# A change to a kernel

A Trainium2 kernel in raw Bass. Each change is traced through the code before it is run; then its result is given, and at the end why.

## The inputs

The reference program's inputs, by name, type and shape:

~~~text
x: float32 [6250, 256]
src: int32 [106250]
dst: int32 [106250]
edge_attr_64: float32 [106250, 64]
L0_gnn_W: float32 [256, 256]
L0_gnn_A: float32 [1, 576]
L1_gnn_W_in: float32 [256, 256]
L1_gnn_b_in: float32 [256]
L1_gnn_W_agg: float32 [3, 256, 256]
L1_gnn_W_self: float32 [3, 256, 256]
L1_gnn_b_hid: float32 [3, 256]
L1_gnn_W_out: float32 [256, 256]
L1_gnn_b_out: float32 [256]
L2_gnn_W_f: float32 [128, 256]
L2_gnn_W_b: float32 [128, 256]
L2_gnn_bias_param: float32 [256]
L3_gnn_W: float32 [256, 256]
~~~

## The kernel

This version passes the check below. Parts that the changes do not touch are left out, as marked.

~~~python
import concourse.bass as bass
from concourse import mybir
# ... lines 3 to 8 stand in the diff
AX = mybir.AxisListType
P = 128
N_NODES = 6250
N_EDGES = 106250
F = 256
E_DIM = 64
NT = -(-N_NODES // P)
NPAD = NT * P
LAST = N_NODES - (NT - 1) * P
J = 8
GE = P * J
NG = -(-N_EDGES // GE)
S = NG * J
EPAD = NG * GE
TAIL = N_EDGES - (NG - 1) * GE
PAD_NODE = NPAD - 1
BIG = 2.0 ** 126
H = F // 2
W0 = F + 4
C_ONE, C_SRC = F, F + 1
EPS = 1e-5
ALPHA = 0.2
def copy(eng, out, in_):
    return eng.tensor_scalar(out, in_, 1.0, None, ALU.mult)
def row_on_all(row):
    return row.rearrange("(a n) -> a n", a=1).to_broadcast([P, row.shape[0]])
def is_int(t, least):
    return isinstance(t, int) and t >= least
class Chain:
    def __init__(self, eng, sem, base=0):
        self.eng, self.sem, self.base, self.n = eng, sem, base, 0
    def __call__(self, ins):
        self.n += 1
        ins.then_inc(self.sem, 1)
        self.eng.wait_ge(self.sem, self.base + self.n)
class Kernel:
    def __init__(self, nc, ctx, ins, out):
        self.nc, self.ctx, self.ins, self.out = nc, ctx, ins, out
        self.scopes = {}
        sb, dram = self.sb, self.dram
        self.rec_by_dst = dram("rec_by_dst", [EPAD, 2], I32)
        self.rec_by_src = dram("rec_by_src", [EPAD, 2], I32)
        self.key_row = dram("key_row", [EPAD], I32)
# ... lines 52 to 55 left out
        self.bounds = sb("bounds", [1, 2, 2, NG], I32)
        self.ident = sb("ident", [P, P], FP32)
        self.ones = sb("ones", [P, P], FP32)
        self.before = sb("before", [P, P], FP32)
        self.col = sb("col", [P, P], FP32)
        self.node_id = sb("node_id", [P, NT], FP32)
        self.tile_no = sb("tile_no", [P, NT], FP32)
        self.neg_base = sb("neg_base", [P, NT], FP32)
    def sb(self, name, shape, dt):
        return self.ctx.enter_context(self.nc.sbuf_tensor(name, shape, dt))
    def ps(self, name, shape, dt):
        return self.ctx.enter_context(self.nc.psum_tensor(name, shape, dt))
    def sem(self, scope, name):
        if scope not in self.scopes:
            self.scopes[scope] = handles = []
            scope.callback(self.nc.all_engine_barrier)
            scope.callback(self.nc.clear_and_free_semaphores, handles)
        self.scopes[scope].append(self.nc.alloc_semaphore(name))
        return self.scopes[scope][-1]
    def dram(self, name, shape, dt):
        return self.nc.dram_tensor(name, shape, dt, kind="Internal").ap()
    def constants(self):
        nc = self.nc
        with ExitStack() as c:
            filled = self.sem(c, "filled")
            made = self.sem(c, "made")
            ids_made = self.sem(c, "ids_made")
            cast = self.sem(c, "cast")
            iot = c.enter_context(nc.sbuf_tensor("iot", [P, P], I32))
            iob = c.enter_context(nc.sbuf_tensor("iob", [P, NT], I32))
            ion = c.enter_context(nc.sbuf_tensor("ion", [P, NT], I32))
            block = c.enter_context(nc.Block())
            @block.gpsimd
            def _(pool):
                pool.memset(self.ident[:, :], 0.0).then_inc(filled, 1)
                pool.memset(self.ones[:, :], 1.0).then_inc(filled, 1)
                pool.memset(self.before[:, :], 1.0).then_inc(filled, 1)
                pool.iota(iot[:, :], pattern=[[1, P]], base=0, channel_multiplier=0).then_inc(ids_made, 1)
                pool.iota(iob[:, :], pattern=[[-P, NT]], base=0, channel_multiplier=0).then_inc(ids_made, 1)
                pool.iota(ion[:, :], pattern=[[P, NT]], base=0, channel_multiplier=1).then_inc(ids_made, 1)
                pool.wait_ge(filled, 3)
                pool.affine_select(out=self.ident[:, :], in_=self.ident[:, :], compare_op=ALU.not_equal, fill=1.0,
                                   base=0, pattern=[[-1, P]], channel_multiplier=1).then_inc(made, 1)
                pool.affine_select(out=self.before[:, :], in_=self.before[:, :], compare_op=ALU.is_gt, fill=0.0,
                                   base=0, pattern=[[1, P]], channel_multiplier=-1).then_inc(made, 1)
                pool.wait_ge(made, 2)
            @block.vector
            def _(dve):
                dve.wait_ge(ids_made, 3)
                dve.tensor_copy(self.col[:, :], iot[:, :]).then_inc(cast, 1)
                dve.tensor_copy(self.neg_base[:, :], iob[:, :]).then_inc(cast, 1)
                dve.tensor_copy(self.node_id[:, :], ion[:, :]).then_inc(cast, 1)
                dve.tensor_copy(self.tile_no[:, :], iot[:, 0:NT]).then_inc(cast, 1)
                dve.wait_ge(cast, 4)
    def edges(self):
        nc = self.nc
        src, dst = self.ins["src"], self.ins["dst"]
        attr = self.ins["edge_attr_64"]
        attr_full = attr[0:(NG - 1) * GE, :].rearrange("(g p j) d -> g p (j d)", p=P, j=J)
# ... lines 115 to 145 stand in the diff
            def _(sp):
                sp.wait_ge(padded, 1)
                for w, a in enumerate((src, dst)):
                    sp.dma_start(ids[:, w, 0:NG - 1, :],
                                 a[0:first].rearrange("(g p j) -> p g j", p=P, j=J)).then_inc(loaded, 16)
                    sp.dma_start(ids[0:whole, w, NG - 1, :],
                                 a[first:first + whole * J].rearrange("(p j) -> p j", j=J)).then_inc(loaded, 16)
# ... lines 153 to 185 stand in the diff
                step = Chain(dve, steps)
                step(dve.tensor_scalar(tile_i[:, :], ids[:, 0, :, :].rearrange("p g j -> p (g j)"),
# ... lines 188 to 196 stand in the diff
                step(dve.tensor_copy(total[:, :], pc[:, 1, 0:NT]))
                step(dve.tensor_tensor_scan(upto[:, :], ones_s[:, 0:NT], total[:, :], 0.0, ALU.mult, ALU.add))
# ... lines 199 to 233 stand in the diff
        with ExitStack() as c:
            def sb(name, shape, dt):
                return c.enter_context(nc.sbuf_tensor(f"{name}{order}", shape, dt))
            def sem(name):
                return self.sem(c, f"{name}{order}")
            rec = sb("rg_rec", [P, NG, J, 2], I32)
            key = sb("rg_key", [P, NG, J], FP32)
            ext = sb("rg_ext", [P, 2, NG], FP32)
            ext_i = sb("rg_exti", [1, 2, NG], I32)
            ext_t = sb("rg_extt", [NG, 2], FP32)
            pT = c.enter_context(nc.psum_tensor(f"rg_pT{order}", [P, 2, P], FP32))
            pR = c.enter_context(nc.psum_tensor(f"rg_pR{order}", [1, 2, P], FP32))
            got, steps, turned, found = sem("rg_got"), sem("rg_steps"), sem("rg_turned"), sem("rg_found")
            block = c.enter_context(nc.Block())
            @block.sync
            def _(sp):
                sp.dma_start(rec[:, :, :, :].rearrange("p g j c -> p g (j c)"),
                             rec_dram.rearrange("(g p j) c -> p g (j c)", p=P, j=J)).then_inc(got, 16)
            @block.vector
            def _(dve):
                step = Chain(dve, steps)
                dve.wait_ge(got, 16)
                step(dve.tensor_copy(key[:, :, :], rec[:, :, :, 1 - order]))
                step(dve.tensor_reduce(ext[:, 0, :], key[:, :, :], AX.X, ALU.min))
                step(dve.tensor_reduce(ext[:, 1, :], key[:, :, :], AX.X, ALU.max))
                dve.wait_ge(turned, 1)
                step(dve.tensor_reduce(ext_t[:, 0:1], pT[0:NG, 0, :], AX.X, ALU.min))
                step(dve.tensor_reduce(ext_t[:, 1:2], pT[0:NG, 1, :], AX.X, ALU.max))
                step(dve.tensor_scalar(ext_t[:, 1:2], ext_t[:, 1:2], float(P), None, ALU.add))
                dve.wait_ge(turned, 2)
                step(dve.tensor_copy(ext_i[:, :, :], pR[:, :, 0:NG]))
                shift = P.bit_length() - 1
                dve.tensor_scalar(self.bounds[0:1, order, :, :], ext_i[:, :, :], shift, None,
                                  ALU.logical_shift_right).then_inc(found, 1)
                dve.wait_ge(found, 1)
            @block.tensor
            def _(pe):
                pe.wait_ge(steps, 3)
                nc.tensor.transpose(pT[0:NG, 0, :], ext[:, 0, :], self.ident[:, :])
                nc.tensor.transpose(pT[0:NG, 1, :], ext[:, 1, :], self.ident[:, :]).then_inc(turned, 1)
                pe.wait_ge(steps, 6)
                nc.tensor.transpose(pR[:, 0, 0:NG], ext_t[:, 0:1], self.ident[0:NG, 0:NG])
                nc.tensor.transpose(pR[:, 1, 0:NG], ext_t[:, 1:2], self.ident[0:NG, 0:NG]).then_inc(turned, 1)
    def tiles_of_group(self, eng, order, g):
        return (eng.value_load(self.bounds[0:1, order, 0, bass.ds(g, 1)], min_val=0, max_val=NT - 1),
                eng.value_load(self.bounds[0:1, order, 1, bass.ds(g, 1)], min_val=1, max_val=NT))
    def aggregate(self, name, order, table, width, acc, at, zero, count=None):
# ... lines 281 to 283 left out
        R, GS = 4, 2
        SL, LAG = 4, 2
        tw = table.shape[1]
        with ExitStack() as c:
            def sb(nm, shape, dt):
                return c.enter_context(nc.sbuf_tensor(f"{name}_{nm}", shape, dt))
            def sem(nm):
                return self.sem(c, f"{name}_{nm}")
            rec = sb("rec", [P, R, J, 2], I32)
# ... lines 293 to 296 left out
            sums = c.enter_context(nc.psum_tensor(f"{name}_sums", [P, SL * 512], FP32))
            if count is not None:
                members = c.enter_context(nc.psum_tensor(f"{name}_members", [P, SL * 512], FP32))
# ... lines 300 to 304 left out
            hot_ready, sums_ready, steps, zeroed, added = sem("hot_ready"), sem("sums_ready"), sem("steps"), sem("zeroed"), sem("added")
            block = c.enter_context(nc.Block())
            n_zeroed = 2 + (1 if zero else 0) + (2 if count is not None else 0)
            @block.sync
            def _(sp):
                with sp.Fori(0, NG // R) as i:
                    for s in range(R):
                        sp.wait_ge(rec_free, i * R + (s + 1))
                        sp.wait_ge(rec_used, i * R + (s + 1))
                        sp.dma_start(rec[:, s, :, :].rearrange("p j c -> p (j c)"),
                                     recs[bass.ds(i * R + s, 1), :, :].rearrange("g p x -> (g p) x")).then_inc(rec_in[s], 16)
            @block.gpsimd
            def _(pool):
                with pool.Fori(0, NG // R) as i:
                    for s in range(R):
                        q = s % GS
                        pool.wait_ge(rec_in[s], i * 16 + 16)
                        pool.wait_ge(rows_free, i * R + (s + 1))
                        pool.sem_inc(pool_turns, 1)
                        for j in range(J):
                            pool.indirect_dma_start(
                                out=rows[:, q, j, :], out_offset=None, in_=table,
                                in_offset=bass.IndirectOffsetOnAxis(ap=rec[:, s, j, order:order + 1], axis=0),
                            ).then_inc(rows_in[q][j], 16)
            @block.vector
            def _(dve):
                dve.memset(one[:, :], 1.0).then_inc(zeroed, 1)
                dve.memset(sums[:, (SL - LAG) * 512:SL * 512], 0.0).then_inc(zeroed, 1)
                if zero:
                    dve.memset(acc[:, :, at:at + width], 0.0).then_inc(zeroed, 1)
# ... lines 335 to 338 left out
                dve.sem_inc(rec_free, R)
                dve.sem_inc(added, LAG)
                dve.sem_inc(hot_ready, 1)
# ... lines 342 to 350 left out
                def add_old(n, sl, b):
                    cell = acc[:, bass.ds(b, 1), at:at + width].rearrange("p a w -> p (a w)")
                    dve.wait_ge(added, n + LAG)
                    if count is not None:
                        many = count[:, bass.ds(b, 1)]
                        dve.tensor_tensor(many, many, members[:, bass.ds(sl * 512, 1)], ALU.add).then_inc(steps, 1)
                    dve.tensor_tensor(cell, cell, sums[:, bass.ds(sl * 512, width)], ALU.add).then_inc(added, 1)
                K = 2 if count is not None else 1
                with dve.Fori(0, NG // R) as i:
                    for s in range(R):
                        dve.wait_ge(rec_in[s], i * 16 + 16)
                        lo, hi = self.tiles_of_group(dve, order, i * R + s)
                        with dve.Fori(lo, hi) as b:
# ... lines 364 to 368 left out
                            dve.tensor_scalar(krel[:, :], rec[:, s, :, 1 - order], self.neg_base[:, bass.ds(b, 1)],
                                              None, ALU.add).then_inc(steps, 1)
                            dve.wait_ge(steps, n * K + 1)
                            dve.tensor_tensor(hot[:, bass.ds(sl * J, J), :], self.col[:, None, :].to_broadcast([P, J, P]),
                                              krel[:, :, None].to_broadcast([P, J, P]), ALU.is_equal).then_inc(hot_ready, 1)
# ... lines 374 to 382 left out
                        dve.sem_inc(rec_free, 1)
                for r in tiles:
# ... lines 385 to 388 left out
                    if count is not None:
                        dve.sem_inc(steps, 1)
# ... lines 391 to 396 left out
                if count is not None:
                    dve.wait_ge(steps, n * K)
                dve.sem_inc(rec_free, 1)
            @block.tensor
            def _(pe):
                pe.wait_ge(zeroed, n_zeroed)
                pe.sem_inc(rows_free, GS)
                pe.sem_inc(rec_used, R)
                pe.sem_inc(sums_ready, LAG)
# ... lines 406 to 409 left out
                with pe.Fori(0, NG // R) as i:
                    for s in range(R):
                        q = s % GS
                        lo, hi = self.tiles_of_group(pe, order, i * R + s)
                        with pe.Fori(lo, hi) as b:
# ... lines 415 to 418 left out
                            out = sums[:, bass.ds(sl * 512, width)]
                            for j in range(J):
                                pe.wait_ge(rows_in[q][j], (i * (R // GS) + (s // GS + 1)) * 16)
                                hot_j = hot[:, bass.ds(sl * J + j, 1), :].rearrange("p a n -> p (a n)")
                                for part in range(3):
                                    last = nc.tensor.matmul(out, hot_j, rows[:, q, j, part * width:(part + 1) * width],
                                                            start=(j == 0 and part == 0), stop=(j == J - 1 and part == 2))
                                if count is not None:
                                    last = nc.tensor.matmul(members[:, bass.ds(sl * 512, 1)], hot_j, one[:, :],
                                                            start=(j == 0), stop=(j == J - 1))
                            last.then_inc(sums_ready, 1)
# ... lines 430 to 432 left out
                        pe.sem_inc(rows_free, 1)
                        pe.sem_inc(rec_used, 1)
    def attention(self, acc, a_dst, degree):
        nc = self.nc
        table, rec_all, place, logit_e = self.tab_z, self.rec, self.place, self.logit_e
        recs = self.rec_by_dst.rearrange("(g p j) c -> g p (j c)", p=P, j=J)
        R, GS = 4, 2
        with ExitStack() as c:
            def sb(nm, shape, dt):
                return c.enter_context(nc.sbuf_tensor(f"at_{nm}", shape, dt))
            def ps(nm, shape):
                return c.enter_context(nc.psum_tensor(f"at_{nm}", shape, FP32))
            def sem(nm):
                return self.sem(c, f"at_{nm}")
            rec = sb("rec", [P, R, J, 2], I32)
            keys = sb("keys", [P, GS, GE], I32)
            rows = sb("rows", [P, GS, J, W0], FP32)
            moved = sb("moved", [P, GS, J, 2], I32)
            target = sb("target", [P, GS, J], I32)
# ... lines 452 to 466 left out
            keep = sb("keep", [P, 1], FP32)
# ... lines 468 to 478 left out
            copied, zeroed, steps, u_ready, ub_ready = sem("copied"), sem("zeroed"), sem("steps"), sem("u_ready"), sem("ub_ready")
            pen_ready, logit_ready, m_ready, fell_ready = sem("pen_ready"), sem("logit_ready"), sem("m_ready"), sem("fell_ready")
# ... lines 481 to 483 left out
            block = c.enter_context(nc.Block())
# ... lines 485 to 488 left out
            def _(sp):
                with sp.Fori(0, NG // R) as i:
                    for s in range(R):
                        q = s % GS
                        sp.wait_ge(rec_free, i * R + (s + 1))
                        sp.dma_start(rec[:, s, :, :].rearrange("p j c -> p (j c)"),
                                     recs[bass.ds(i * R + s, 1), :, :].rearrange("g p x -> (g p) x")).then_inc(rec_in[s], 16)
                        sp.wait_ge(keys_free, i * R + (s + 1))
                        sp.dma_start(keys[:, q, :],
                                     self.key_row.rearrange("(g e) -> g e", e=GE)[bass.ds(i * R + s, 1), :]
                                     .to_broadcast([P, GE])).then_inc(keys_in[q], 16)
            @block.gpsimd
            def _(pool):
                def scatter(g, q, reused):
                    if reused is not None:
                        pool.wait_ge(sent[q], reused)
                    pool.tensor_copy(moved[:, q, :, :], rec_all[:, bass.ds(g, 1), :, :].rearrange("p g j c -> p (g j) c")
                                     ).then_inc(copied, 1)
                    pool.tensor_copy(target[:, q, :], place[:, bass.ds(g * J, J)]).then_inc(copied, 1)
                    pool.wait_ge(copied, g * 2 + 2)
                    pool.sem_inc(pool_turns, 1)
# ... lines 510 to 514 left out
                def gather(g, s, q, rec_at):
                    pool.wait_ge(rec_in[s], rec_at)
                    pool.wait_ge(rows_free, g + 1)
                    pool.sem_inc(pool_turns, 1)
# ... lines 519 to 526 left out
                with pool.Fori(1, NG // R) as i:
# ... lines 528 to 533 left out
            def _(dve):
# ... lines 535 to 541 left out
                dve.sem_inc(rec_free, R)
                dve.sem_inc(keys_free, GS)
                dve.sem_inc(logit_ready, 1)
                dve.sem_inc(leaky_ready, 1)
                dve.sem_inc(added, 1)
# ... lines 547 to 552 left out
                def add_last(sl, b):
                    cell = acc[:, bass.ds(b, 1), 0:F].rearrange("p a w -> p (a w)")
                    return dve.scalar_tensor_tensor(cell, cell, keep_old[:, :], sums[:, bass.ds((1 - sl) * 512, F)],
                                                    ALU.mult, ALU.add)
                with dve.Fori(0, NG // R) as i:
                    for s in range(R):
# ... lines 559 to 562 left out
                        dve.tensor_tensor(u[:, :], rows[:, q, :, C_SRC],
                                          logit_e[:, bass.ds(g, 1), :].rearrange("p g j -> p (g j)"), ALU.add).then_inc(u_ready, 1)
                        dve.wait_ge(u_ready, g + 1)
                        dve.wait_ge(keys_in[q], (i * (R // GS) + (s // GS + 1)) * 16)
                        lo, hi = limits(dve, g)
                        with dve.Fori(lo, hi) as b:
# ... lines 569 to 574 left out
                            dve.wait_ge(logit_ready, n + 1)
                            dve.tensor_scalar(pen[:, :, :], keys[:, q, :].rearrange("p (e j) -> p j e", j=J),
                                              self.node_id[:, at_b], -BIG, ALU.not_equal, ALU.mult).then_inc(pen_ready, 1)
# ... lines 578 to 580 left out
                            dve.sem_inc(dve_turns, 1)
                            dve.tensor_tensor_reduce(out=logit[:, :, :], in0=u_on_nodes[:, :, :], in1=pen[:, :, :], scale=1.0,
                                                     scalar=-BIG, op0=ALU.add, op1=ALU.max,
                                                     accum_out=tmax[:, :]).then_inc(logit_ready, 1)
                            dve.wait_ge(logit_ready, n + 2)
# ... lines 586 to 588 left out
                            dve.tensor_scalar(mneg[:, :], mnew[:, :], -1.0, None, ALU.mult).then_inc(m_ready, 1)
# ... lines 590 to 594 left out
                            dve.scalar_tensor_tensor(leaky[:, :, :], shifted[:, :, :], ALPHA, shifted[:, :, :],
                                                     ALU.mult, ALU.max).then_inc(leaky_ready, 1)
                            dve.wait_ge(sums_ready, n + 1)
                            add_last(sl, b_last).then_inc(added, 1)
                            for half in range(2):
                                dve.wait_ge(turned, n * 2 + half + 1)
# ... lines 601 to 613 left out
                        dve.sem_inc(rec_free, 1)
                        dve.sem_inc(keys_free, 1)
# ... lines 616 to 621 left out
                dve.sem_inc(dve_turns, 1)
            @block.scalar
            def _(act):
                act.sem_inc(shifted_ready, 1)
                act.sem_inc(w_ready, 1)
                act.sem_inc(counted, 1)
                npair = act.alloc_register("at_act_pairs")
                act.reg_mov(npair, 0)
                with act.Fori(0, NG) as g:
                    lo, hi = limits(act, g)
                    with act.Fori(lo, hi) as b:
                        n = act.snap(npair)
                        act.wait_ge(logit_ready, n + 2)
# ... lines 635 to 642 left out
                        act.activation(keep[:, :], fell[:, :], ACT.Exp).then_inc(keep_ready, 1)
# ... lines 644 to 648 left out
            def _(pe):
                pe.wait_ge(zeroed, 6)
                pe.sem_inc(rows_free, GS)
                pe.sem_inc(sums_ready, 1)
# ... lines 653 to 656 left out
                with pe.Fori(0, NG // R) as i:
                    for s in range(R):
                        q = s % GS
                        g = i * R + s
                        lo, hi = limits(pe, g)
                        pe.wait_ge(rows_in[q], (i * (R // GS) + (s // GS + 1)) * (16 * J))
                        pe.wait_ge(u_ready, g + 1)
                        for j in range(J):
                            last = nc.tensor.transpose(u_on_nodes[:, j, :], u[:, j:j + 1].to_broadcast([P, P]), self.ident[:, :])
                        last.then_inc(ub_ready, 1)
                        with pe.Fori(lo, hi) as b:
# ... lines 668 to 670 left out
                            for j in range(J):
                                last = nc.tensor.transpose(w_turned[:, j, :], w[:, j, :], self.ident[:, :])
# ... lines 673 to 675 left out
                            for j in range(J):
                                if j % (J // 2) == 0:
                                    pe.wait_ge(w_e_ready, n * 2 + (j // (J // 2) + 1))
                                last = nc.tensor.matmul(sums[:, bass.ds(sl * 512, F)], w_e[:, j, :], rows[:, q, j, 0:F],
# ... lines 680 to 685 left out
    def product(self, name, terms, vectors, finish, finish_steps, prepare=None, prepare_steps=0, bufs=(), stores=()):
        nc = self.nc
        nk = len(terms)
        with ExitStack() as c:
            def sb(nm, shape, dt):
                return c.enter_context(nc.sbuf_tensor(f"{name}_{nm}", shape, dt))
            def sem(nm):
                return self.sem(c, f"{name}_{nm}")
# ... lines 694 to 706 left out
            pT = c.enter_context(nc.psum_tensor(f"{name}_pT", [P, 2, 4, P], FP32))
            pY = c.enter_context(nc.psum_tensor(f"{name}_pY", [P, 2, 512], FP32))
            loaded, prepared, fetched, turned, xT_ready = sem("loaded"), sem("prepared"), sem("fetched"), sem("turned"), sem("xT_ready")
# ... lines 710 to 721 left out
            def _(sp):
                for dst, src in loads:
                    sp.dma_start(dst, src).then_inc(loaded, 16)
                def body(t, s, used):
                    sp.wait_ge(finished, t + 1)
                    for rows, part in stores:
                        sp.dma_start(rows.rearrange("(b p) f -> b p f", p=P)[bass.ds(t, 1), :, :]
                                     .rearrange("b p f -> (b p) f"), part(buf, s)).then_inc(stored[s], 16)
                if stores:
                    over_tiles(sp, body)
                    for s in range(2):
                        sp.wait_ge(stored[s], 16 * len(stores) * ((NT + 1 - s) // 2))
# ... lines 734 to 756 left out
            def _(act):
                def fetch(t, s):
                    if prepare:
                        act.wait_ge(prepared, t + 1)
                    for k, (a, _) in enumerate(terms):
                        act.activation(xin[:, s, k, :], tile(a, t)[:, 0:F], ACT.Copy).then_inc(fetched, 1)
                fetch(0, 0)
                fetch(1, 1)
                def body(t, s, used):
                    act.wait_ge(turned, t + 1)
                    act.activation(xT[:, s, :, :], pT[:, s, 0:2 * nk, :], ACT.Copy).then_inc(xT_ready, 1)
                    if not is_int(t, NT - 2):
                        fetch(t + 2, s)
                over_tiles(act, body)
            @block.tensor
            def _(pe):
                def turn(t, s):
                    pe.wait_ge(fetched, (t + 1) * nk)
                    for k in range(nk):
                        for h in range(2):
                            last = nc.tensor.transpose(pT[:, s, 2 * k + h, :], xin[:, s, k, h * P:(h + 1) * P],
                                                       self.ident[:, :])
                    last.then_inc(turned, 1)
                def body(t, s, used):
# ... lines 781 to 785 left out
                    for k in range(nk):
                        for h in range(2):
                            last = nc.tensor.matmul(pY[:, s, 0:F], xT[:, s, 2 * k + h, :], weights[k][:, h, :],
# ... lines 789 to 794 left out
    def statistics(self, name, combine, steps_of_tile, setup=None, setup_steps=0, vectors=()):
        nc = self.nc
        with ExitStack() as c:
            def sem(nm):
                return self.sem(c, f"{name}_{nm}")
            vecs = [c.enter_context(nc.sbuf_tensor(f"{name}_v{k}", [P, v.shape[0]], FP32)) for k, v in enumerate(vectors)]
            ssteps, tsteps, loaded = sem("ssteps"), sem("tsteps"), sem("loaded")
            block = c.enter_context(nc.Block())
            @block.sync
            def _(sp):
                for dst, v in zip(vecs, vectors):
                    sp.dma_start(dst[:, :], row_on_all(v)).then_inc(loaded, 16)
            @block.vector
            def _(dve):
                if vectors:
                    dve.wait_ge(loaded, 16 * len(vectors))
                step = Chain(dve, ssteps)
                if setup:
                    setup(dve, step)
                with dve.Fori(0, NT) as t:
                    step = Chain(dve, tsteps, t * (steps_of_tile + 4))
                    combine(dve, step, t, vecs)
                    self.moments(dve, step, t)
                    assert step.n == steps_of_tile + 4
# ... lines 819 to 832 left out
            def _(dve):
                dve.tensor_scalar(var, var, EPS, None, ALU.add).then_inc(added, 1)
                dve.wait_ge(rooted, 1)
                dve.reciprocal(var, var).then_inc(inverted, 1)
                dve.wait_ge(inverted, 1)
            @block.scalar
            def _(act):
                act.wait_ge(added, 1)
                act.activation(var, var, ACT.Sqrt).then_inc(rooted, 1)
# ... lines 842 to 851 left out
    def load_nodes(self):
        nc = self.nc
        x, w_z, w_f, w_b = (self.ins[n] for n in ("x", "L0_gnn_W", "L2_gnn_W_f", "L2_gnn_W_b"))
        with ExitStack() as c:
            wr = c.enter_context(nc.sbuf_tensor("ln_w", [P, 4, F], FP32))
            pw = c.enter_context(nc.psum_tensor("ln_pw", [P, 4, 2, P], FP32))
            cleared, nodes_in, w_in, turned, kept = (self.sem(c, f"ln_{n}")
# ... lines 859 to 861 left out
            def _(sp):
                sp.dma_start(wr[:, 0:2, :], w_z.rearrange("(c m) k -> m c k", m=P)).then_inc(w_in, 16)
                sp.dma_start(wr[:, 2, :], w_f).then_inc(w_in, 16)
                sp.dma_start(wr[:, 3, :], w_b).then_inc(w_in, 16)
                sp.wait_ge(cleared, 1)
                sp.dma_start(self.x[:, 0:NT - 1, :], x[0:(NT - 1) * P, :].rearrange("(b p) f -> p b f", p=P)).then_inc(nodes_in, 16)
                sp.dma_start(self.x[0:LAST, NT - 1, :], x[(NT - 1) * P:N_NODES, :]).then_inc(nodes_in, 16)
                sp.wait_ge(nodes_in, 32)
            @block.vector
            def _(dve):
                dve.memset(self.x[:, NT - 1, :], 0.0).then_inc(cleared, 1)
                dve.wait_ge(turned, 1)
                for m in range(4):
                    dst = (self.w_z, self.w_fb)[m // 2]
                    dve.tensor_copy(dst[:, :, (m % 2) * P:(m % 2 + 1) * P], pw[:, m, :, :]).then_inc(kept, 1)
                dve.wait_ge(kept, 4)
            @block.tensor
            def _(pe):
                pe.wait_ge(w_in, 48)
                for m in range(4):
                    for h in range(2):
                        last = nc.tensor.transpose(pw[:, m, h, :], wr[:, m, h * P:(h + 1) * P], self.ident[:, :])
                last.then_inc(turned, 1)
    def degree_factors(self):
        nc = self.nc
        with ExitStack() as c:
            steps, rooted = (self.sem(c, f"df_{n}") for n in ("steps", "rooted"))
# ... lines 889 to 906 left out
            def _(act):
                act.wait_ge(steps, 4)
                for a in (self.r_in, self.r_out, safe):
                    act.activation(a[:, :], a[:, :], ACT.Sqrt).then_inc(rooted, 1)
    def finish_nodes(self):
        nc = self.nc
        CH = 7
        with ExitStack() as c:
            steps, stored = (self.sem(c, f"fn_{n}") for n in ("steps", "stored"))
            block = c.enter_context(nc.Block())
            @block.vector
            def _(dve):
                with dve.Fori(0, NT) as t:
                    step = Chain(dve, steps, t)
                    self.normalize(dve, step, t)
            @block.sync
            def _(sp):
                for b in range(0, NT - CH, CH):
                    sp.wait_ge(steps, b + CH)
                    sp.dma_start(self.out[b * P:(b + CH) * P, :].rearrange("(b p) f -> p b f", p=P),
                                 self.x[:, b:b + CH, :]).then_inc(stored, 16)
                b = NT - CH
                sp.wait_ge(steps, NT)
                sp.dma_start(self.out[b * P:(NT - 1) * P, :].rearrange("(b p) f -> p b f", p=P),
                             self.x[:, b:NT - 1, :]).then_inc(stored, 16)
                sp.dma_start(self.out[(NT - 1) * P:N_NODES, :], self.x[0:LAST, NT - 1, :]).then_inc(stored, 16)
                sp.wait_ge(stored, 16 * (NT // CH + 1))
def tile(a, t):
    return a[:, bass.ds(t, 1), :].rearrange("p b f -> p (b f)")
def build(nc, ins, out):
    with ExitStack() as ctx:
        k = Kernel(nc, ctx, ins, out)
        sb = k.sb
# ... lines 940 to 945 left out
        k.rest = sb("rest", [P, F], FP32)
# ... lines 947 to 957 left out
        with ExitStack() as c:
            def scoped(name, shape, dt):
                return c.enter_context(nc.sbuf_tensor(name, shape, dt))
# ... lines 961 to 1068 left out
~~~

## The check

Each version is built for the chip and then run in the instruction-level simulator with its race detector on. The run must end, and the outputs must be finite and agree with the reference within bounds. A version can fail by a data race, a semaphore race, a deadlock, NaN or inf, wrong values, a read of memory that it has not written, or a refusal by the build. The simulator fills memory that was never written with NaN and refuses most reads of bytes that still belong to an earlier tile.

## Change 1, to the kernel above

~~~diff
--- before.py
+++ after.py
@@ -3,6 +3,7 @@
 from contextlib import ExitStack
 FP32 = mybir.dt.float32
 I32 = mybir.dt.int32
+U8 = mybir.dt.uint8
 BF16 = mybir.dt.bfloat16
 ALU = mybir.AluOpType
 ACT = mybir.ActivationFunctionType
@@ -115,31 +116,38 @@
         first = (NG - 1) * GE
         whole, rest = TAIL // J, TAIL % J
         rec, place, logit_e = self.rec, self.place, self.logit_e
+        ATS = 4
+        assert (NG - 4) % ATS == 0 and J * E_DIM == 4 * P
         with ExitStack() as c:
             def sb(name, shape, dt):
                 return c.enter_context(nc.sbuf_tensor(name, shape, dt))
             def sem(name):
                 return self.sem(c, name)
             ids = sb("ids", [P, 2, NG, J], I32)
-            tile_i = sb("tile_i", [P, S], I32)
+            tile_i = place
             tile_f = sb("tile_f", [P, S], FP32)
-            is_b = sb("is_b", [P, S], FP32)
+            is_b = sb("is_b", [P, NT, S], U8)
             run = sb("run", [P, S], FP32)
-            here = sb("here", [P, S], FP32)
+            here = sb("here", [P, 2, S], FP32)
             place_f = sb("place_f", [P, S], FP32)
             ones_s = sb("ones_s", [P, S], FP32)
             counts = sb("counts", [P, NT], FP32)
             total = sb("total", [P, NT], FP32)
             upto = sb("upto", [P, NT], FP32)
             start = sb("start", [P, NT], FP32)
-            a_e = sb("a_e", [P, E_DIM], FP32)
-            at = sb("at", [P, 2, J, E_DIM], FP32)
-            prod = sb("prod", [P, J, E_DIM], FP32)
+            a_e = sb("a_e", [P, 2], FP32)
+            at = sb("at", [P, ATS, J, E_DIM], FP32)
+            at_last = sb("at_last", [P, J, E_DIM], FP32)
+            at_T = sb("at_T", [P, 2, J // 2, P], FP32)
             pc = c.enter_context(nc.psum_tensor("pc", [P, 2, 256], FP32))
+            p_at = c.enter_context(nc.psum_tensor("p_at", [P, 2, J // 2, P], FP32))
+            p_logit = c.enter_context(nc.psum_tensor("p_logit", [P, 2, 512], FP32))
             padded, packed, stored = sem("padded"), sem("packed"), sem("stored")
-            loaded, consts, summed = sem("loaded"), sem("consts"), sem("summed")
-            attr_in = [sem(f"attr_in{q}") for q in range(2)]
-            attr_free, steps, tile_steps, attr_steps = sem("attr_free"), sem("steps"), sem("tile_steps"), sem("attr_steps")
+            loaded, consts, summed, cleared = sem("loaded"), sem("consts"), sem("summed"), sem("cleared")
+            attr_in = [sem(f"attr_in{q}") for q in range(ATS)]
+            last_in, attr_free, steps, tile_steps = sem("last_in"), sem("attr_free"), sem("steps"), sem("tile_steps")
+            at_T_ready, logit_ready, logit_out = sem("at_T_ready"), sem("logit_ready"), sem("logit_out")
+            here_ready, placed, scanned = sem("here_ready"), sem("placed"), sem("scanned")
             block = c.enter_context(nc.Block())
             n_loads = 2 * (3 if rest else 2)
             @block.sync
@@ -153,33 +161,35 @@
                     if rest:
                         sp.dma_start(ids[whole:whole + 1, w, NG - 1, 0:rest],
                                      a[first + whole * J:N_EDGES].rearrange("(p j) -> p j", p=1)).then_inc(loaded, 16)
-                sp.dma_start(a_e[:, :], row_on_all(self.ins["L0_gnn_A"][0, 2 * F:2 * F + E_DIM])).then_inc(consts, 16)
+                sp.wait_ge(cleared, 3)
+                for k in range(2):
+                    sp.dma_start(a_e[k * E_DIM:(k + 1) * E_DIM, k:k + 1],
+                                 self.ins["L0_gnn_A"][0, 2 * F:2 * F + E_DIM].rearrange("(d a) -> d a", a=1)
+                                 ).then_inc(consts, 16)
+                sp.dma_start(at_last[0:whole, :, :],
+                             attr[first:first + whole * J, :].rearrange("(p j) d -> p j d", j=J)).then_inc(last_in, 16)
+                if rest:
+                    sp.dma_start(at_last[whole:whole + 1, 0:rest, :],
+                                 attr[first + whole * J:N_EDGES, :].rearrange("(p j) d -> p j d", p=1)
+                                 ).then_inc(last_in, 16)
                 sp.wait_ge(packed, 2)
                 sp.dma_start(self.rec_by_dst.rearrange("(g p j) c -> p g (j c)", p=P, j=J),
                              rec[:, :, :, :].rearrange("p g j c -> p g (j c)")).then_inc(stored, 16)
                 sp.wait_ge(loaded, 16 * n_loads)
                 sp.dma_start(self.key_row.rearrange("(g p j) -> p g j", p=P, j=J), ids[:, 1, :, :]).then_inc(stored, 16)
-                with sp.Fori(0, (NG - 2) // 2) as i:
-                    for q in range(2):
-                        sp.wait_ge(attr_free, i * 2 + (q + 1))
-                        sp.dma_start(at[:, q, :, :].rearrange("p j d -> p (j d)"),
-                                     attr_full[bass.ds(i * 2 + q, 1), :, :].rearrange("g p x -> (g p) x")
-                                     ).then_inc(attr_in[q], 16)
-                sp.wait_ge(attr_free, NG - 1)
-                sp.dma_start(at[:, 0, :, :].rearrange("p j d -> p (j d)"), attr_full[NG - 2, :, :]).then_inc(attr_in[0], 16)
-                sp.wait_ge(attr_free, NG)
-                sp.wait_ge(padded, 2)
-                sp.dma_start(at[0:whole, 1, :, :],
-                             attr[first:first + whole * J, :].rearrange("(p j) d -> p j d", j=J)).then_inc(attr_in[1], 16)
-                if rest:
-                    sp.dma_start(at[whole:whole + 1, 1, 0:rest, :],
-                                 attr[first + whole * J:N_EDGES, :].rearrange("(p j) d -> p j d", p=1)
-                                 ).then_inc(attr_in[1], 16)
+                def load(g, q):
+                    sp.wait_ge(attr_free, g + 1)
+                    sp.dma_start(at[:, q, :, :].rearrange("p j d -> p (j d)"),
+                                 attr_full[bass.ds(g, 1), :, :].rearrange("g p x -> (g p) x")).then_inc(attr_in[q], 16)
+                with sp.Fori(0, (NG - 4) // ATS) as i:
+                    for q in range(ATS):
+                        load(i * ATS + q, q)
+                for g in range(NG - 4, NG - 1):
+                    load(g, g % ATS)
                 sp.wait_ge(stored, 32)
             @block.vector
             def _(dve):
                 dve.memset(ids[:, :, NG - 1, :], PAD_NODE).then_inc(padded, 1)
-                dve.sem_inc(attr_free, 2)
                 dve.wait_ge(loaded, 16 * n_loads)
                 for w in range(2):
                     dve.tensor_copy(rec[:, :, :, w], ids[:, w, :, :]).then_inc(packed, 1)
@@ -188,9 +198,9 @@
                                        P.bit_length() - 1, None, ALU.logical_shift_right))
                 step(dve.tensor_copy(tile_f[:, :], tile_i[:, :]))
                 step(dve.memset(ones_s[:, :], 1.0))
-                step(dve.memset(place_f[:, :], 0.0))
                 with dve.Fori(0, NT) as b:
-                    dve.tensor_scalar(is_b[:, :], tile_f[:, :], self.tile_no[:, bass.ds(b, 1)], 0.0,
+                    dve.tensor_scalar(is_b[:, bass.ds(b, 1), :].rearrange("p b s -> p (b s)"), tile_f[:, :],
+                                      self.tile_no[:, bass.ds(b, 1)], 0.0,
                                       ALU.is_equal, ALU.add, accum_out=counts[:, bass.ds(b, 1)]).then_inc(tile_steps, 1)
                     dve.wait_ge(tile_steps, b + 1)
                 dve.wait_ge(summed, 1)
@@ -199,35 +209,101 @@
                 step(dve.tensor_tensor(start[:, :], upto[:, :], total[:, :], ALU.subtract))
                 step(dve.tensor_tensor(start[:, :], start[:, :], pc[:, 0, 0:NT], ALU.add))
                 step(dve.tensor_scalar(start[:, :], start[:, :], 1.0, None, ALU.subtract))
-                with dve.Fori(0, NT) as b:
-                    tstep = Chain(dve, tile_steps, b * 4 + NT)
-                    tile_no = self.tile_no[:, bass.ds(b, 1)]
-                    tstep(dve.tensor_scalar(is_b[:, :], tile_f[:, :], tile_no, None, ALU.is_equal))
-                    tstep(dve.tensor_tensor_scan(run[:, :], ones_s[:, :], is_b[:, :], start[:, bass.ds(b, 1)],
-                                                 ALU.mult, ALU.add))
-                    tstep(dve.tensor_tensor(here[:, :], is_b[:, :], run[:, :], ALU.mult))
-                    tstep(dve.tensor_tensor(place_f[:, :], place_f[:, :], here[:, :], ALU.add))
+                def places(b, s, scans):
+                    dve.tensor_tensor_scan(run[:, :], ones_s[:, :],
+                                           is_b[:, bass.ds(b, 1), :].rearrange("p b s -> p (b s)"), start[:, bass.ds(b, 1)],
+                                           ALU.mult, ALU.add).then_inc(scanned, 1)
+                    dve.wait_ge(scanned, scans)
+                    dve.wait_ge(placed, b + 1)
+                    dve.scalar_tensor_tensor(here[:, s, :], tile_f[:, :], self.tile_no[:, bass.ds(b, 1)], run[:, :],
+                                             ALU.is_equal, ALU.mult).then_inc(here_ready, 1)
+                    dve.wait_ge(here_ready, scans)
+                with dve.Fori(0, NT // 2) as i:
+                    for s in range(2):
+                        places(i * 2 + s, s, i * 2 + (s + 1))
+                for b in range(NT // 2 * 2, NT):
+                    places(b, b % 2, b + 1)
+                dve.wait_ge(placed, NT + 2)
                 step(dve.tensor_copy(place[:, :], place_f[:, :]))
-                dve.wait_ge(consts, 16)
-                def logits(g, q, wait, base):
-                    dve.wait_ge(attr_in[q], wait)
-                    astep = Chain(dve, attr_steps, base)
-                    astep(dve.tensor_tensor(prod[:, :, :], at[:, q, :, :],
-                                            a_e[:, None, :].to_broadcast([P, J, E_DIM]), ALU.mult))
-                    dve.sem_inc(attr_free, 1)
-                    astep(dve.tensor_reduce(logit_e[:, bass.ds(g, 1), :].rearrange("p g j -> p (g j)"),
-                                            prod[:, :, :], AX.X, ALU.add))
-                with dve.Fori(0, (NG - 2) // 2) as i:
-                    for q in range(2):
-                        logits(i * 2 + q, q, i * 16 + 16, (i * 2 + q) * 2)
-                logits(NG - 2, 0, 16 * (NG // 2), 2 * (NG - 2))
-                dve.memset(at[:, 1, :, :], 0.0).then_inc(padded, 1)
-                logits(NG - 1, 1, 16 * ((NG - 2) // 2 + (2 if rest else 1)), 2 * (NG - 1))
+            @block.gpsimd
+            def _(pool):
+                pool.memset(a_e[:, :], 0.0).then_inc(cleared, 1)
+                pool.memset(at_last[:, :, :], 0.0).then_inc(cleared, 1)
+                pool.memset(place_f[:, :], 0.0).then_inc(cleared, 1)
+                pool.sem_inc(placed, 2)
+                pool.wait_ge(cleared, 3)
+                def add(b, s):
+                    pool.wait_ge(here_ready, b + 1)
+                    pool.tensor_tensor(place_f[:, :], place_f[:, :], here[:, s, :], ALU.add).then_inc(placed, 1)
+                    pool.wait_ge(placed, b + 3)
+                with pool.Fori(0, NT // 2) as i:
+                    for s in range(2):
+                        add(i * 2 + s, s)
+                for b in range(NT // 2 * 2, NT):
+                    add(b, b % 2)
+            @block.scalar
+            def _(act):
+                act.sem_inc(at_T_ready, 2)
+                act.sem_inc(logit_out, 2)
+                def fetch(g, q):
+                    act.wait_ge(attr_free, g + (ATS + 1))
+                    act.wait_ge(logit_ready, g + 1)
+                    act.activation(at_T[:, q, :, :], p_at[:, q, :, :], ACT.Copy).then_inc(at_T_ready, 1)
+                def keep(g, q):
+                    act.wait_ge(logit_ready, g + 3)
+                    act.activation(logit_e[:, bass.ds(g, 1), :].rearrange("p g j -> p (g j)"), p_logit[:, q, 0:J],
+                                   ACT.Copy).then_inc(logit_out, 1)
+                fetch(0, 0)
+                with act.Fori(0, (NG - 4) // ATS) as i:
+                    for q in range(ATS):
+                        fetch(i * ATS + (q + 1), (q + 1) % 2)
+                        keep(i * ATS + q, q % 2)
+                for g in range(NG - 4, NG):
+                    if g < NG - 1:
+                        fetch(g + 1, (g + 1) % 2)
+                    keep(g, g % 2)
             @block.tensor
             def _(pe):
-                pe.wait_ge(tile_steps, NT)
-                nc.tensor.matmul(pc[:, 0, 0:NT], self.before[:, :], counts[:, :], start=True, stop=True)
-                nc.tensor.matmul(pc[:, 1, 0:NT], self.ones[:, :], counts[:, :], start=True, stop=True).then_inc(summed, 1)
+                pe.wait_ge(consts, 32)
+                pe.sem_inc(attr_free, ATS)
+                pe.sem_inc(logit_ready, 2)
+                def turn(g, q, attributes):
+                    pe.wait_ge(at_T_ready, g + 1)
+                    for k in range(J // 2):
+                        last = nc.tensor.transpose(p_at[:, q, k, :],
+                                                   attributes[:, 2 * k:2 * k + 2, :].rearrange("p j d -> p (j d)"),
+                                                   self.ident[:, :])
+                    last.then_inc(attr_free, 1)
+                def dot(g, q):
+                    pe.wait_ge(at_T_ready, g + 3)
+                    pe.wait_ge(logit_out, g + 1)
+                    for k in range(J // 2):
+                        last = nc.tensor.matmul(p_logit[:, q, 2 * k:2 * k + 2], at_T[:, q, k, :], a_e[:, :],
+                                                start=True, stop=True)
+                    last.then_inc(logit_ready, 1)
+                pe.wait_ge(attr_in[0], 16)
+                turn(0, 0, at[:, 0])
+                half = (NG - 4) // ATS // 2
+                for lo, hi in ((0, half), (half, (NG - 4) // ATS)):
+                    with pe.Fori(lo, hi) as i:
+                        for q in range(ATS):
+                            r = (q + 1) % ATS
+                            pe.wait_ge(attr_in[r], i * 16 + 16 * (1 + (q + 1) // ATS))
+                            turn(i * ATS + (q + 1), (q + 1) % 2, at[:, r])
+                            dot(i * ATS + q, q % 2)
+                    if lo == 0:
+                        pe.wait_ge(tile_steps, NT)
+                        nc.tensor.matmul(pc[:, 0, 0:NT], self.before[:, :], counts[:, :], start=True, stop=True)
+                        nc.tensor.matmul(pc[:, 1, 0:NT], self.ones[:, :], counts[:, :],
+                                         start=True, stop=True).then_inc(summed, 1)
+                for g in range(NG - 4, NG):
+                    if g < NG - 2:
+                        pe.wait_ge(attr_in[(g + 1) % ATS], 16 * ((g + 1) // ATS + 1))
+                        turn(g + 1, (g + 1) % 2, at[:, (g + 1) % ATS])
+                    elif g == NG - 2:
+                        pe.wait_ge(last_in, 16 * (2 if rest else 1))
+                        turn(g + 1, (g + 1) % 2, at_last)
+                    dot(g, g % 2)
     def ranges(self, order):
         nc = self.nc
         rec_dram = (self.rec_by_dst, self.rec_by_src)[order]
~~~

### Trace

1. Hunks in order.
   - `U8` is added as a dtype.
   - `ATS = 4`; `tile_i` becomes an alias of `place`; `is_b` becomes U8 `[P, NT, S]`; `here` gets two slots; `at` gets four; `at_last`, `at_T`, `p_at` and `p_logit` are new; the semaphores are renewed.
   - SP loads `a_e` as two columns, loads `at_last`, and streams 103 full groups through four slots.
   - DVE keeps the 49 masks, then runs scan and select. Pool clears buffers and accumulates `place_f`.
   - ACT evacuates `p_at` and `p_logit`. PE transposes, takes dots, and issues the two `pc` matmuls halfway.

2. Constants: NT = 49, NG = 104, S = 832, TAIL = 778, whole = 97, rest = 2. The assert sees 100 % 4 = 0 and 8·64 = 512 = 4·128. There are 25 trips of four, then groups 100 to 103.

3. Space. `is_b` is 49·832 = 40768 bytes per partition, and this scope's printed buffers come to about 82 KiB. The persistent buffers are partly left out, so the total against about 208 KiB cannot be formed. PSUM: `pc` takes one bank, and `p_at` and `p_logit` take two each, since each q slice is 2 KiB. That is five of eight.

4. Does `tile_i = place` destroy something? Shift to `place`, copy to `tile_f`, and the final `tensor_copy(place, place_f)` are all chained DVE steps. Nothing printed reads `place` in between, and `place` already serves as the int32 source of the scatter targets. Closed by `step(dve.tensor_copy(tile_f...))`.

5. U8 mask. The values are 0 and 1, so U8 is exact. `accum_out=counts` stays FP32, so the accumulation is not narrow. The scan reads an FP32 stream and a U8 stream; VectorE computes in fp32 internally and converts integer inputs, as the Trainium skill's VectorE page says. A one-byte operand may start anywhere, so offset b·832 is legal. Every mask is written before its scan: each trip waits `tile_steps` b+1.

6. DVE and Pool exchange. `placed` starts at 2.
   - b=0: the scan raises `scanned` to 1, `placed` ≥ 1 holds, slot 0 is written, and `here_ready` becomes 1. Pool's add 0 raises `placed` to 3, which it awaits as b+3.
   - b=2 needs `placed` ≥ 3, so add 0 has finished with slot 0.
   - b=48 uses slot 0 with scans = 49 and needs 49, so adds through 46 are done.
   - The final count is 2+49 = 51 = NT+2, which DVE awaits before copying `place_f`.
   
   `run` is reused only after `here_ready` reaches scans. Pool's add-to-add dependency is closed by its own `placed` wait. `(tile_f == tile_no) * run` equals the old mask product.

7. Who initialises `a_e`, `at_last` and `place_f`? Pool clears all three, and both SP and Pool wait `cleared` 3. SP then writes rows 0–63 of column 0 and rows 64–127 of column 1; PE waits `consts` 32. `at_last` receives partitions 0–96 fully and two entries of partition 97; all else is zero. Two DMAs make `last_in` 32, matching `16 * (2 if rest else 1)`. The removed second `padded` increment has no remaining waiter.

8. Attribute slots. `attr_free` starts at 4, so loads 0–3 proceed; load 4 needs 5, which is turn 0. In the loop, trip i=0, q=3 waits `attr_in[0]` at 32, which is load 4. Trip i=12, q=0 waits `attr_in[1]` at 208, the thirteenth load of slot 1 (group 49). Trip i=24, q=3 waits 416 on slot 0, the 26th load (group 100). The tail waits 416 on slots 1 and 2 for groups 101 and 102. One load per slot is in flight, since the next follows the turn that awaited its predecessor.

9. PE and ACT exchange; `at_T_ready`, `logit_ready` and `logit_out` start at 2.
   - turn(g) needs `at_T_ready` g+1, hence fetch g−2, so its `p_at` bank is free.
   - fetch(g) needs `attr_free` g+5, hence turn g, and `logit_ready` g+1, hence dot g−2, so `at_T[q]` is free.
   - dot(g) needs fetch g and keep g−2. keep(g) needs dot g.
   
   First trip: turn 0, fetch 0, turn 1, dot 0, fetch 1, keep 0. At the last, dot 103 needs `at_T_ready` 106 = 2+104 and `logit_out` 104 = 2+102. No cycle appears.

10. Do PE and ACT meet in a bank? PE turns g+1 into the other `p_at` bank from fetch g, and dot g writes the other `p_logit` bank from keep g−1. `pc` has its own bank and DVE reads it after `summed`. Closed by the slot waits above.

11. Arithmetic. Each transpose yields `[(j d), p]` for two j values. With that as stationary operand, `a_e` of shape `[128, 2]` gives columns 2k and 2k+1 as the two dot products. Each matmul has start and stop, and the columns are disjoint, so clearing a bank's bits loses no sum. ACT may read PSUM; Pool touches only SBUF.

12. Could the halfway `pc` wait deadlock? PE stops after 12 trips for `tile_steps` 49. DVE reaches that from `loaded` alone, before it waits on `summed`. SP's loads depend on `packed`, `loaded` and `attr_free`, none of which needs the stopped PE to move first. Closed.

13. End of scope. Increments from keep 102 and keep 103 take `logit_out` to 106, yet the highest wait is dot 103's 104. Can the semaphore clear, or a later `logit_e` reader, overtake them? Other printed routines finish with explicit waits such as `dve.wait_ge(kept, 4)`; ACT here has none. The clear follows the exit of `nc.Block()` and precedes the explicit barrier. A draining barrier on that exit would close this, since a drain waits for engine idle (the Trainium skill's PSUM page); whether the exit has one is not printed. It remains the one open risk.

14. Weighing. Every loop count, slot, bank and operand closes on printed lines. The riskiest new reuse is `here` between DVE and Pool, closed by `dve.wait_ge(placed, b + 1)`. The unawaited last two ACT writes could instead show as a semaphore race, but only if the block exit does not order completion. The forecast is a pass, with that reservation.

Verdict before the run: it passes the check (chance of passing: 62 in 100).

### Result

The version passed the check.

## Why change 1 passed

A near version failed with a semaphore race:

~~~text
SemaphoreRace: DVE (I-288) waits for semaphore $120 placed >= 1, which can be met by Pool (I-321) (incremented it to 1) and also by Pool (I-322) (incremented it to 3): on hardware the wait may pass after either.
~~~

From that version to this one:

~~~diff
--- before.py
+++ after.py
@@ -162,5 +162,5 @@
                         sp.dma_start(ids[whole:whole + 1, w, NG - 1, 0:rest],
                                      a[first + whole * J:N_EDGES].rearrange("(p j) -> p j", p=1)).then_inc(loaded, 16)
-                sp.wait_ge(cleared, 2)
+                sp.wait_ge(cleared, 3)
                 for k in range(2):
                     sp.dma_start(a_e[k * E_DIM:(k + 1) * E_DIM, k:k + 1],
@@ -224,5 +224,5 @@
                 for b in range(NT // 2 * 2, NT):
                     places(b, b % 2, b + 1)
-                dve.wait_ge(placed, NT + 3)
+                dve.wait_ge(placed, NT + 2)
                 step(dve.tensor_copy(place[:, :], place_f[:, :]))
             @block.gpsimd
@@ -230,11 +230,11 @@
                 pool.memset(a_e[:, :], 0.0).then_inc(cleared, 1)
                 pool.memset(at_last[:, :, :], 0.0).then_inc(cleared, 1)
-                pool.memset(place_f[:, :], 0.0).then_inc(placed, 1)
+                pool.memset(place_f[:, :], 0.0).then_inc(cleared, 1)
                 pool.sem_inc(placed, 2)
-                pool.wait_ge(placed, 3)
+                pool.wait_ge(cleared, 3)
                 def add(b, s):
                     pool.wait_ge(here_ready, b + 1)
                     pool.tensor_tensor(place_f[:, :], place_f[:, :], here[:, s, :], ALU.add).then_inc(placed, 1)
-                    pool.wait_ge(placed, b + 4)
+                    pool.wait_ge(placed, b + 3)
                 with pool.Fori(0, NT // 2) as i:
                     for s in range(2):
~~~

The easiest place to break is the `placed` counter between DVE and Pool. In the passing version only `pool.sem_inc(placed, 2)` seeds it. The memset of `place_f` counts on `cleared`, which Pool awaits with `pool.wait_ge(cleared, 3)` before any add. So DVE's first `dve.wait_ge(placed, b + 1)`, for 1, can be met only by that seed: add 0 increments only after `here_ready` reaches 1, which follows this wait. For b = 2 the wait for 3 means add 0 has finished with slot 0 of `here`.

The near version put the memset on `placed` too. Its message matches: I-321, likely the memset, raises it to 1, and I-322, likely the `sem_inc`, to 3, and DVE's wait for 1 can be met after either. The rule behind the message: an increment that a wait did not count, but that could stand in for one it counted, must be ordered after the wait, or after the increments that the wait counted; there the `sem_inc` was ordered after neither.

In that version the seed totals 3 while DVE's unchanged wait stays `b + 1`. So b = 2, waiting for 3, could overwrite slot 0 before add 0 had read it. That consequence was not run; the message stops at the first wait. Pool's own waits, b + 4 there and b + 3 now, fit their seeds. The simulator's pass settles nothing about the chip.

The trace in hindsight. Step 6 decided it: the seed of 2 and the waits b+1, b+3 and NT+2 = 51 recount correctly. It did not ask whether increments with no order between them could meet the first `placed` wait, the near version's fault.

Step 3 is false: "about 82 KiB" is 82520 bytes, 80.6 KiB.

Step 12 is false: "none of which needs the stopped PE". `attr_free` comes from PE; after 12 trips it is 4 + 49 = 53, and load 53 needs 54. The wait still closes because DVE's masks need no attribute load.

Step 13's doubt rested on an unprinted block exit; the run reported no race there. Step 3's total rested on left-out buffers; the build accepted it.

To carry over. When a change adds a slot counter with a starting credit, check that each increment its first wait does not count, but that could stand in for one it counts, is ordered after that wait or after the increments it counts, and that the credit matches each wait's offset; count a buffer's initial clear on another semaphore, or order the credit after it.
